# A change to a kernel

A Trainium2 kernel in raw Bass. Each change is traced through the code before it is run; then its result is given, and at the end why.

## The inputs

The reference program's inputs, by name, type and shape:

~~~text
x: float32 [3125, 128]
src: int32 [103125]
dst: int32 [103125]
edge_attr_64: float32 [103125, 64]
edge_type_64: int32 [103125]
edge_weight1: float32 [103125, 1]
node_vec1: float32 [3125, 1]
L0_gnn_query_embedding: float32 [1, 128]
L0_gnn_relation_embeddings: float32 [64, 128]
L0_gnn_Wq: float32 [256, 128]
L0_gnn_bq: float32 [128]
L0_gnn_Wk: float32 [256, 128]
L0_gnn_bk: float32 [128]
L0_gnn_Wv: float32 [128, 128]
L0_gnn_bv: float32 [128]
L0_gnn_Wo: float32 [128, 128]
L0_gnn_bo: float32 [128]
L1_gnn_W1: float32 [128, 128]
L1_gnn_a_src1: float32 [8, 16]
L1_gnn_a_dst1: float32 [8, 16]
L1_gnn_b1: float32 [128]
L1_gnn_W2: float32 [128, 128]
L1_gnn_a_src2: float32 [8, 16]
L1_gnn_a_dst2: float32 [8, 16]
L1_gnn_b2: float32 [128]
L2_gnn_Wq: float32 [128, 128]
L2_gnn_bq: float32 [128]
L2_gnn_Wk: float32 [128, 128]
L2_gnn_bk: float32 [128]
L2_gnn_Wv: float32 [128, 128]
L2_gnn_bv: float32 [128]
L2_gnn_We: float32 [64, 8]
L2_gnn_be: float32 [8]
L2_gnn_Wc1: float32 [1, 32]
L2_gnn_bc1: float32 [32]
L2_gnn_Wc2: float32 [32, 8]
L2_gnn_bc2: float32 [8]
L2_gnn_Wd1: float32 [1, 16]
L2_gnn_bd1: float32 [16]
L2_gnn_Wd2: float32 [16, 8]
L2_gnn_bd2: float32 [8]
L2_gnn_Wo: float32 [128, 128]
L2_gnn_bo: float32 [128]
L2_gnn_gamma: float32 [128]
L2_gnn_beta: float32 [128]
~~~

## The kernel

This version passes the check below. Parts that the changes do not touch are left out, as marked.

~~~python
from contextlib import ExitStack
import concourse.bass as bass
from concourse import mybir
ALU = mybir.AluOpType
ACT = mybir.ActivationFunctionType
AX = mybir.AxisListType
F32 = mybir.dt.float32
BF16 = mybir.dt.bfloat16
I32 = mybir.dt.int32
U32 = mybir.dt.uint32
P = 128
HEADS = 8
# ... lines 13 to 15 left out
RC = RUN // SLOTS
EP = 125
# ... lines 18 to 23 left out
def take(engine, semaphore, n=1):
    engine.wait_ge(semaphore, n)
    engine.sem_inc(semaphore, -n)
class Chain:
    def __init__(self, engine, semaphore):
        self.engine, self.semaphore, self.count = engine, semaphore, 0
    def mark(self, instruction):
        self.count += 1
        instruction.then_inc(self.semaphore, 1)
# ... lines 33 to 45 left out
def program(nc, a, out):
    N, D = a["x"].shape
    E = a["src"].shape[0]
    NB = -(-N // P)
    NPAD = NB * P
    TAIL = N - (NB - 1) * P
    EC = E // EP
    assert EP * EC == E and D == P
    HD = D // HEADS
# ... lines 55 to 62 stand in the diff
    JMAX = E // SLOTS + NB + 2 * RC
    V = HD + 1
    HV = HEADS * V
    W0 = D + HV
    W1 = HV + HEADS
    REC = 2 * HEADS
    TYPES = a["L0_gnn_relation_embeddings"].shape[0]
    SCALE = 1.0 / HD ** 0.5
    with ExitStack() as ctx:
        def sb(name, shape, dt=F32):
            return ctx.enter_context(nc.sbuf_tensor(name, shape, dt))
        made = {}
        def s(name):
            if name not in made:
                made[name] = ctx.enter_context(nc.semaphore(name))
            return made[name]
        def dram(name, shape, dt=F32):
            return nc.dram_tensor(name, shape, dt, kind="Internal").ap()
        rec_id = dram("rec_id", [E + RUN, 2], I32)
        rec_ft = dram("rec_ft", [E + RUN, REC])
# ... lines 83 to 88 stand in the diff
        ident = sb("ident", [P, P])
        ones = sb("ones", [P, P])
        zerob = sb("zerob", [P, P], BF16)
        zero_i = sb("zero_i", [RUN, REC], I32)
        before = sb("before", [P, P])
        iota_r = sb("iota_r", [P, P])
# ... lines 95 to 106 left out
        w_g = [sb(f"w_g{n}", [P, D + REC]) for n in range(2)]
        a_col = sb("a_col", [P, 4])
        a_blk = sb("a_blk", [P, REC])
        b_g = [sb(f"b_g{n}", [P, D]) for n in range(2)]
        w_l2 = sb("w_l2", [P, 3 * D])
        b_l2 = sb("b_l2", [P, 3 * D])
        wo2 = sb("wo2", [P, D])
        bo2 = sb("bo2", [P, D])
        gam = sb("gam", [P, D])
# ... lines 116 to 122 stand in the diff
        bc1 = sb("bc1", [P, CW])
        wc2 = sb("wc2", [P, CG * HEADS])
        bc2 = sb("bc2", [P, HEADS])
        xs = sb("xs", [P, NB, D])
        own0 = sb("own0", [P, NB, D])
# ... lines 128 to 133 stand in the diff
        dis = sb("dis", [P, NB])
        real = sb("real", [P, NB])
        padneg = sb("padneg", [P, NB])
        bounds = sb("bounds", [1, NB + 1], I32)
        rbounds = sb("rbounds", [1, NB + 1], I32)
        mvs = sb("mvs", [P, NB, 2])
# ... lines 140 to 160 left out
        stage1 = sb("stage1", [P, W1])
# ... lines 162 to 164 left out
        bank = [ctx.enter_context(nc.psum_tensor(f"bank{n}", [P, 512], F32)) for n in range(8)]
        ps_t, ps_p, ps_rel = bank[0], bank[1], bank[2:4]
        with ExitStack() as early:
            def eb(name, shape, dt=F32):
                return early.enter_context(nc.sbuf_tensor(name, shape, dt))
            dst_i = eb("dst_i", [EP, EC], I32)
            rec_i = eb("rec_i", [EP, EC, 2], I32)
            src_i = eb("src_i", [EP, EC], I32)
            typ_i = eb("typ_i", [EP, EC], I32)
            int_t = eb("int_t", [EP, EC], I32)
            dst_f = eb("dst_f", [EP, EC])
            lo = [eb(f"lo{n}", [EP, EC]) for n in range(2)]
            hi = [eb(f"hi{n}", [EP, EC]) for n in range(2)]
            oh_lo = [eb(f"oh_lo{k}", [EP, 2, CH, P], BF16) for k in range(HB)]
            oh_hi = [eb(f"oh_hi{k}", [EP, 2, CH, NB], BF16) for k in range(HB)]
# ... lines 180 to 194 left out
            before_nb = before[0:NB, 0:NB + 1]
            def bc(v, n=P):
                return v.partition_broadcast(n)
            with nc.Block() as block:
                @block.sync
                def _(sp):
# ... lines 201 to 205 left out
                    loads = [
# ... lines 207 to 215 left out
                        (w_l2[:, 0:D], a["L2_gnn_Wk"]), (w_l2[:, D:2 * D], a["L2_gnn_Wv"]), (w_l2[:, 2 * D:], a["L2_gnn_Wq"]),
                        (b_l2[:, 0:D], bc(a["L2_gnn_bk"])), (b_l2[:, D:2 * D], bc(a["L2_gnn_bv"])),
                        (b_l2[:, 2 * D:], bc(a["L2_gnn_bq"])),
                        (wo2[:], a["L2_gnn_Wo"]), (bo2[:], bc(a["L2_gnn_bo"])),
                        (gam[:], bc(a["L2_gnn_gamma"])), (bet[:], bc(a["L2_gnn_beta"])),
                        (b_ft[:, 0:HEADS], bc(a["L2_gnn_be"], 1)), (b_ft[:, HEADS:], bc(a["L2_gnn_bd2"], 1)),
# ... lines 222 to 227 stand in the diff
                    for to, of in loads:
                        sp.dma_start(to, of).then_inc(s("weights"), 16)
                        n += 16
                    sp.wait_ge(s("cleared"), 1)
                    for i in range(2):
                        sp.dma_start(we2[i * ED:(i + 1) * ED, i * HEADS:(i + 1) * HEADS], a["L2_gnn_We"]).then_inc(s("weights"), 16)
                        n += 16
                    for i in range(8):
                        sp.dma_start(wd2[i * HD:(i + 1) * HD, i * HEADS:(i + 1) * HEADS], a["L2_gnn_Wd2"]).then_inc(s("weights"), 16)
# ... lines 237 to 245 stand in the diff
                        sp.dma_start(inf[:, 0:NB - 1, 4], nv[0:(NB - 1) * P].rearrange("(b p) o -> p (b o)", p=P)).then_inc(s("weights"), 16)
                        sp.dma_start(inf[0:TAIL, NB - 1:NB, 4], nv[(NB - 1) * P:N]).then_inc(s("weights"), 16)
                    n += 32
                    sp.dma_start(rec_id[E:E + RUN], zero_i[:, 0:2]).then_inc(s("weights"), 16)
                    sp.dma_start(rec_ft[E:E + RUN], zero_i[:].bitcast(F32)).then_inc(s("weights"), 16)
                    n += 32
                    take(sp, s("rec_ready"))
                    sp.dma_start(rec_id[0:E].rearrange("(p c) w -> p c w", p=EP), rec_i[:]).then_inc(s("weights"), 16)
# ... lines 254 to 259 left out
                    sp.wait_ge(s("weights"), n)
                    sp.sem_inc(s("weights"), -n)
                    sp.sem_inc(s("weights_in"), 2)
                    sp.wait_ge(s("info_stored"), 16 * NB)
                    sp.dma_start(info[:], info_d.rearrange("(b p) w -> p b w", p=P)).then_inc(s("info_in"), 16)
                @block.gpsimd
                def _(pool):
                    ch = Chain(pool, s("pool_chain"))
                    ch.mark(pool.memset(zerob[:], 0.0))
                    ch.mark(pool.memset(zero_i[:], 0))
# ... lines 270 to 276 stand in the diff
                    ch.mark(pool.memset(head_of[:], 1.0))
                    ch.mark(pool.memset(stage0[:], 1.0))
                    ch.mark(pool.memset(own1[:], 1.0))
                    ch.mark(pool.iota(iota_r[:], [[1, P]], base=0, channel_multiplier=0, allow_small_or_imprecise_dtypes=True))
                    ch.mark(pool.iota(iota_p[:], [[0, 1]], base=0, channel_multiplier=1, allow_small_or_imprecise_dtypes=True))
                    ch.mark(pool.iota(run_at[:], [[SLOTS, RC]], base=0, channel_multiplier=0, allow_small_or_imprecise_dtypes=True))
# ... lines 283 to 286 left out
                    ch.mark(pool.affine_select(out=ident[:], in_=ones[:], pattern=[[-1, P]], compare_op=ALU.is_equal,
                                               fill=0.0, base=0, channel_multiplier=1))
                    ch.mark(pool.affine_select(out=before[:], in_=before[:], pattern=[[1, P]], compare_op=ALU.is_gt,
                                               fill=0.0, base=0, channel_multiplier=-1))
                    ch.link(pool.affine_select(out=head_of[:], in_=head_of[:], pattern=[[-HD, HEADS]], compare_op=ALU.is_ge,
                                               fill=0.0, base=0, channel_multiplier=1))
                    ch.link(pool.affine_select(out=head_of[:], in_=head_of[:], pattern=[[HD, HEADS]], compare_op=ALU.is_ge,
                                               fill=0.0, base=HD - 1, channel_multiplier=-1))
# ... lines 295 to 297 left out
                    for b in range(NB):
                        pool.indirect_dma_start(info_d, bass.IndirectOffsetOnAxis(ap=rank_i[:, b:b + 1].bitcast(U32), axis=0),
                                                inf[:, b, :], None).then_inc(s("info_stored"), 16)
                @block.vector
                def _(dve):
# ... lines 303 to 308 left out
                    for n, nodes in enumerate([dst_i, src_i]):
# ... lines 310 to 320 left out
                    with dve.Fori(0, EC // (CH * HB)) as i:
                        for k in range(HB):
                            c = i * (CH * HB) + k * CH
                            take(dve, s(f"onehot_free{k}"))
                            for n in range(2):
                                dve.tensor_tensor(oh_lo[k][:, n], iota_r[0:EP].unsqueeze(1).broadcast_to([EP, CH, P]),
                                                  lo[n][:, bass.ds(c, CH)].unsqueeze(2).broadcast_to([EP, CH, P]),
                                                  ALU.is_equal).then_inc(s(f"onehot_ready{k}"), 1)
                                dve.tensor_tensor(oh_hi[k][:, n], iota_r[0:EP, 0:NB].unsqueeze(1).broadcast_to([EP, CH, NB]),
                                                  hi[n][:, bass.ds(c, CH)].unsqueeze(2).broadcast_to([EP, CH, NB]),
                                                  ALU.is_equal).then_inc(s(f"onehot_ready{k}"), 1)
                    take(dve, s("counted"))
                    for k in range(HB):
                        take(dve, s(f"onehot_free{k}"))
                    ch.mark(dve.tensor_copy(deg[:], bank[4][:, 0:NB]))
                    ch.mark(dve.tensor_copy(inf[:, :, 2], bank[4][:, 0:NB]))
                    ch.mark(dve.tensor_copy(inf[:, :, 3], bank[5][:, 0:NB]))
# ... lines 338 to 346 left out
                    ch.link(dve.tensor_copy(tot[:], bank[6][:, NB:2 * NB]))
                    ch.link(dve.tensor_tensor_scan(cum[:], ones[:, 0:NB], tot[:], 0.0, ALU.mult, ALU.add))
                    ch.link(dve.tensor_tensor(cum[:], cum[:], tot[:], ALU.subtract))
                    ch.link(dve.tensor_tensor(inf[:, :, 1], cum[:], bank[6][:, 0:NB], ALU.add))
                    take(dve, s("keys"), 16)
                    with dve.Fori(0, NB) as b:
                        dve.tensor_scalar(greater[:], keyall[:], key[:, bass.ds(b, 1)], 0.0, ALU.is_gt, ALU.add,
                                          accum_out=rank[:, bass.ds(b, 1)]).then_inc(s("ranked"), 1)
# ... lines 355 to 358 left out
                    for n in range(2):
# ... lines 360 to 365 left out
                        dve.tensor_copy(w_t[:], bank[0][:, 0:D]).then_inc(s("wt_ready"), 1)
                        take(dve, s("wa_ready"))
                        ch.link(dve.tensor_copy(w_g[n][:, D:], bank[1][:, 0:REC]))
# ... lines 369 to 371 left out
                    ch.mark(dve.tensor_tensor(b_l0[:, 0:D], b_l0[:, 0:D], bank[7][:, 0:D], ALU.add))
                    ch.link(dve.tensor_tensor(b_l0[:, 2 * D:], b_l0[:, 2 * D:], bank[7][:, D:2 * D], ALU.add))
# ... lines 374 to 382 left out
                    ch.link(dve.tensor_reduce(blk_max[:, 0:1], bank[0][0:NB, 0:P], AX.X, ALU.max))
# ... lines 384 to 394 left out
                    ch.mark(dve.tensor_copy(bounds[:], bank[6][0:1, 0:NB + 1]))
                    ch.link(dve.tensor_copy(rbounds[:], bank[6][0:1, 32:32 + NB + 1]))
# ... lines 397 to 405 left out
                def _(act):
                    take(act, s("dis_arg"))
                    act.activation(cum[:], dis[:], ACT.Ln).then_inc(s("act_chain"), 1)
                    take(act, s("act_chain"))
                    act.activation(tot[:], cum[:], ACT.Exp, scale=-0.5).then_inc(s("dis_exp"), 1)
                @block.tensor
                def _(pe):
                    for k in range(HB):
                        pe.sem_inc(s(f"onehot_free{k}"), 1)
                    take(pe, s("consts"), 1)
                    for n in range(2):
                        pe.matmul(bank[4 + n][:, 0:NB], zerob[:], zerob[:, 0:NB], start=True, stop=False, skip_group_check=True)
                    with pe.Fori(0, EC // (CH * HB)) as i:
                        for k in range(HB):
                            take(pe, s(f"onehot_ready{k}"), 4)
                            for c in range(CH):
                                for n in range(2):
                                    last = pe.matmul(bank[4 + n][:, 0:NB], oh_lo[k][:, n, c], oh_hi[k][:, n, c],
                                                     start=False, stop=False, skip_group_check=True)
                            last.then_inc(s(f"onehot_free{k}"), 1)
                    for n in range(2):
                        last = pe.matmul(bank[4 + n][:, 0:NB], zerob[:], zerob[:, 0:NB], start=False, stop=True, skip_group_check=True)
                    last.then_inc(s("counted"), 1)
                    take(pe, s("deg_ready"))
                    pe.matmul(bank[6][:, 0:NB], before[:], deg[:], start=True, stop=True)
                    pe.matmul(bank[6][:, NB:2 * NB], ones[:], deg[:], start=True, stop=True).then_inc(s("sums_ready"), 1)
                    pe.wait_ge(s("weights_in"), 2)
                    for n in range(2):
                        take(pe, s("a_ready"))
                        pe.transpose(bank[0][:, 0:D], w_g[n][:, 0:D], ident[:]).then_inc(s("wt_psum"), 1)
                        take(pe, s("wt_ready"))
                        pe.matmul(bank[1][:, 0:REC], w_t[:], a_blk[:], start=True, stop=True).then_inc(s("wa_ready"), 1)
                    pe.matmul(bank[7][:, 0:2 * D], qe[:].broadcast_to([P, P]), w_bot[:], start=True, stop=True).then_inc(s("query_ready"), 1)
                    take(pe, s("degp_ready"))
                    pe.transpose(bank[0][0:NB, 0:P], deg[:], ident[:]).then_inc(s("degt_ready"), 1)
                    take(pe, s("blk_ready"))
                    pe.matmul(bank[6][0:1, 0:NB + 1], blk_max[:, 0:1], before_nb, start=True, stop=True)
                    pe.matmul(bank[6][0:1, 32:32 + NB + 1], blk_max[:, 1:2], before_nb, start=True, stop=True).then_inc(s("bnd_ready"), 1)
        def block_range(engine, b, table=bounds, most=JMAX):
# ... lines 445 to 491 stand in the diff
                pe.matmul(o[:, 2 * n:2 * n + 2, 0:HEADS], a_t[k][:, n], we2[:].rearrange("p (c h) -> p c h", c=2),
                          start=False, stop=True, skip_group_check=True)
            pe.matmul(o[:, 2 * pairs:, 0:HEADS], a_t[k][0:ED, pairs], we2[0:ED, 0:HEADS].unsqueeze(1),
                      start=False, stop=True, skip_group_check=True)
            for n, (c, m) in enumerate(groups):
                last = pe.matmul(o[:, c:c + m, HEADS:], h_t[k][0:m * HD, n],
# ... lines 498 to 507 stand in the diff
            act.activation(fts[k][:].rearrange("p c f -> p (c f)"), ps_f[k], ACT.Copy).then_inc(s("act_chain"), 1)
            take(act, s("act_chain"))
            act.dma_start(fts_d[:, bass.ds(t * CB, CB)], fts[k][:]).then_inc(s(f"fts_free{k}"), 16)
        with ExitStack() as mid:
            def eb(name, shape, dt=F32):
                return mid.enter_context(nc.sbuf_tensor(name, shape, dt))
# ... lines 514 to 524 left out
            with nc.Block() as block:
                @block.gpsimd
                def _(pool):
                    with pool.Fori(0, NB) as b:
                        start, end = block_range(pool, b, rbounds)
                        with pool.Fori(start, end) as r:
                            take(pool, s("run_ready"))
                            pool.indirect_dma_start(rec[:].rearrange("p s w -> p (s w)"), None, rec_id,
                                                    bass.IndirectOffsetOnAxis(ap=at_i[:].bitcast(U32), axis=0)).then_inc(s("run_in"), 16)
                    for b in range(NB):
                        pool.indirect_dma_start(xs[:, b, :], None, a["x"],
                                                bass.IndirectOffsetOnAxis(ap=permx[:, b:b + 1].bitcast(U32), axis=0)).then_inc(s("x_in"), 16)
                    pool.wait_ge(s("x_in"), 16 * NB)
                @block.vector
                def _(dve):
# ... lines 540 to 542 left out
                    with dve.Fori(0, NB) as b:
                        start, end = block_range(dve, b, rbounds)
                        ch.mark(dve.tensor_copy(left[:], info[:, bass.ds(b, 1), 2]))
                        ch.link(dve.tensor_copy(at_f[:], info[:, bass.ds(b, 1), 1]))
                        ch.close()
                        with dve.Fori(start, end) as r:
# ... lines 549 to 559 left out
                            ch.mark(dve.tensor_scalar(el_i[:, :, 0:SLOTS], src_f[:].rearrange("p (c s) -> p c s", s=SLOTS),
                                                      float(NPAD - 1), None, ALU.add))
                            ch.mark(dve.tensor_scalar(left[:], left[:], -float(RUN), None, ALU.add))
                            ch.link(dve.tensor_scalar(at_f[:], at_f[:], float(RUN), None, ALU.add))
                            dve.sem_inc(s("el_ready"), 1)
                            ch.close()
# ... lines 566 to 602 stand in the diff
                    with sp.Fori(0, NB) as b:
                        start, end = block_range(sp, b, bounds, JMAX - RC)
                        with sp.Fori(start, end, RC) as j:
                            take(sp, s("el_ready"))
                            sp.dma_start(el_idx[bass.ds(j, RC)].rearrange("j p s -> p j s"), el_i[:]).then_inc(s("el_stored"), 16)
                            sp.dma_start(el_msk[bass.ds(j, RC)].rearrange("j p s -> p j s"), el_m[:]).then_inc(s("el_stored"), 16)
                            for h in range(2):
                                sp.dma_start(el_typ[bass.ds(j, RC), h].rearrange("j p s -> p j s"), el_t[:, :, h]).then_inc(s("el_stored"), 16)
# ... lines 611 to 618 left out
        feat = sb("feat", [P, SLOTS, REC])
        ft = sb("ft", [P, SLOTS, REC])
# ... lines 621 to 631 left out
        def dve_rsqrt(dve, ch, v, to, make_v, t, one_column=True):
# ... lines 633 to 642 left out
        def dve_layernorm(dve, ch, x, to, relu=True):
# ... lines 644 to 649 left out
        def pe_project(pe, w, n):
            take(pe, s("hid_ready"))
            pe.transpose(ps_t[:, 0:P], hid[:], ident[:]).then_inc(s("hid_turned"), 1)
# ... lines 653 to 661 left out
        def dve_table(dve, ch, b, number):
            ch.link(dve.tensor_copy(stage_i[:], perm[:, bass.ds(b, 1)]))
            dve.sem_inc(s("table_ready"), 1)
        def blk(t, b, c0, c1):
            return t[:, bass.ds(b, 1), c0:c1].rearrange("p o c -> p (o c)")
# ... lines 667 to 669 left out
        def dve_to_l0(dve, ch, b, wait):
            ch.link(dve.tensor_scalar(hid[:], blk(xs, b, 0, D), mvs[:, bass.ds(b, 1), 0], rstds[:, bass.ds(b, 1)], ALU.subtract, ALU.mult))
# ... lines 672 to 675 left out
            ch.mark(dve.tensor_tensor(stage0[:, D:].rearrange("p (h v) -> p h v", h=HEADS)[:, :, 0:HD],
                                      heads(ps_p[:, D:2 * D]), heads(b_l0[:, D:2 * D]), ALU.add))
            ch.link(dve.tensor_copy(stage_i[:], perm[:, bass.ds(b, 1)]))
# ... lines 679 to 681 left out
        def dve_to_conv(dve, ch, b, wait, number):
            dve_project(dve, ch)
            ch.mark(dve.tensor_copy(blk(own1, b, 0, HV).rearrange("p (h v) -> p h v", h=HEADS)[:, :, 0:HD], heads(ps_p[:, 0:D])))
            ch.link(dve.tensor_copy(blk(own1, b, HV, HV + REC), ps_p[:, D:D + REC]))
            wait()
            ch.mark(dve.tensor_scalar(stage1[:, HV:W1], blk(own1, b, HV, W1), padneg[:, bass.ds(b, 1)], None, ALU.add))
            ch.mark(dve.tensor_copy(stage1[:, 0:HV], blk(own1, b, 0, HV)))
            dve_table(dve, ch, b, number)
        def dve_softmax_mean(dve, ch, state, eps):
            by_head = state.rearrange("p (h v) -> p h v", h=HEADS)
            ch.link(dve.tensor_scalar(den[:], by_head[:, :, HD], eps, None, ALU.add))
            ch.link(dve.reciprocal(den[:], den[:]))
            ch.link(dve.tensor_tensor(heads(tmp[:]), by_head[:, :, 0:HD], den[:].unsqueeze(2).broadcast_to([P, HEADS, HD]), ALU.mult))
# ... lines 695 to 725 left out
        def act_after_conv3(act):
            take(act, s("logits_ready"))
            act.activation(tmp2[:], tmp[:], ACT.Exp, accum_out=col[:, 1:2]).then_inc(s("act_chain"), 1)
            take(act, s("act_chain"))
            act.activation(col[:, 2:3], col[:, 1:2], ACT.Ln).then_inc(s("log_sum"), 1)
        def after_l2(dve, ch, b, wait):
# ... lines 732 to 734 left out
            ch.link(dve.tensor_tensor(heads(hid[:]), heads(blk(own2, b, D, 2 * D)), den[:].unsqueeze(2).broadcast_to([P, HEADS, HD]), ALU.mult))
# ... lines 736 to 744 left out
            ch.link(dve.tensor_scalar(stage2[:], hid[:], dis[:, bass.ds(b, 1)], None, ALU.mult))
            ch.mark(dve.tensor_copy(blk(own0, b, 0, D), stage2[:]))
            dve_table(dve, ch, b, 5)
        def after_l3(dve, ch, b, wait):
            ch.link(dve.tensor_scalar(tmp[:], land2[0][:, HALF, :], dis[:, bass.ds(b, 1)], None, ALU.mult))
# ... lines 750 to 752 left out
        def slots(ap, n):
            return ap.unsqueeze(1).broadcast_to([P, n, ap.shape[1]])
# ... lines 755 to 761 left out
        def act_weights(act):
            take(act, s("shifted"))
            act.activation(sc[:, SLOTS, :], top[:], ACT.Copy)
            act.activation(wt[:], sh[:], ACT.Exp).then_inc(s("exped"), 1)
        def dve_weigh(dve, ch):
            ch.link(dve.tensor_tensor(prod[:].rearrange("p s (h v) -> p s h v", h=HEADS),
                                      work[:, :, 0:HV].rearrange("p s (h v) -> p s h v", h=HEADS),
                                      wt[:].unsqueeze(3).broadcast_to([P, S1, HEADS, V]), ALU.mult))
# ... lines 770 to 775 left out
        def dve_mask(dve, ch):
            ch.link(dve.tensor_tensor(now, now, msk[:].unsqueeze(2).broadcast_to([P, SLOTS, HEADS]), ALU.add))
            dve.sem_inc(s("msk_free"), 1)
        def chunk_l0(dve, ch, b, j, landed):
# ... lines 780 to 788 left out
        def chunk_conv(dve, ch, b, j, landed):
# ... lines 790 to 794 left out
        def chunk_l2(dve, ch, b, j, landed):
# ... lines 796 to 802 left out
            ch.link(dve.tensor_tensor(now, now, slots(cons[:, bass.ds(b, 1), :].rearrange("p o c -> p (o c)"), SLOTS), ALU.mult))
# ... lines 804 to 809 left out
        def chunk_l3(dve, ch, b, j, landed):
            for h in range(2):
                dve.wait_ge(landed[h], 16 * HALF * (j + 1))
                ch.link(dve.tensor_reduce(land2[1 - h][:, HALF, :], land2[h][:].rearrange("p s c -> p c s"), AX.X, ALU.add))
                dve.sem_inc(s(f"rows_free{h}"), 1)
        def act_onehot(act):
            take(act, s("typ_in"), 32)
            act.activation(typ_d[:], typ[:], ACT.Square, bias=neg_p[:]).then_inc(s("act_chain"), 1)
            take(act, s("act_chain"))
            act.sem_inc(s("typ_free"), 1)
            take(act, s("onehot_free"))
            act.activation(onehot[:].rearrange("t p s -> t (p s)"), typ_d[:], ACT.Relu, bias=1.0, scale=-1.0).then_inc(s("act_chain"), 1)
            take(act, s("act_chain"))
            act.sem_inc(s("onehot_in"), 1)
        def act_copy_l0(act, n, landed):
            take(act, s("work_free"))
            for h in range(2):
                act.wait_ge(landed[h], 16 * HALF * (n + 1))
                act.activation(work[:, h * HALF:(h + 1) * HALF, 0:HV], land0[h][:, :, D:W0], ACT.Copy).then_inc(s(f"rows_free{h}"), 1)
        def act_copy_conv(act, n, landed):
            take(act, s("work_free"))
            for h in range(2):
                act.wait_ge(landed[h], 16 * HALF * (n + 1))
                act.activation(work[:, h * HALF:(h + 1) * HALF, :], land1[h][:], ACT.Copy).then_inc(s("act_chain"), 1)
                take(act, s("act_chain"))
                act.sem_inc(s(f"rows_free{h}"), 1)
                act.sem_inc(s("copied"), 1)
        def act_copy_l2(act, n, landed):
            take(act, s("work_free"))
            for h in range(2):
                act.wait_ge(landed[h], 16 * HALF * (n + 1))
                act.activation(work[:, h * HALF:(h + 1) * HALF, 0:D], land2[h][:, 0:HALF, :], ACT.Copy).then_inc(s("act_chain"), 1)
                take(act, s("act_chain"))
# ... lines 843 to 845 left out
            act.activation(ft[:], feat[:], ACT.Copy).then_inc(s("act_chain"), 1)
            take(act, s("act_chain"))
# ... lines 848 to 862 left out
        def scatter(pool, stage, target, rows=P):
            take(pool, s("table_ready"))
            pool.indirect_dma_start(target, bass.IndirectOffsetOnAxis(ap=stage_i[0:rows].bitcast(U32), axis=0),
                                    stage[0:rows], None).then_inc(s("table_stored"), 16)
        with nc.Block() as block:
            @block.gpsimd
            def _(pool):
                with pool.Fori(0, NB) as b:
                    scatter(pool, stage0, table[0])
                pool.wait_ge(s("table_stored"), 16 * NB)
            @block.vector
            def _(dve):
# ... lines 875 to 877 left out
                ch.link(dve.tensor_tensor(nodes, wc1[:].unsqueeze(1).broadcast_to([P, NB, CW]),
                                          info[:, :, 4:5].broadcast_to([P, NB, CW]), ALU.mult))
                ch.link(dve.tensor_tensor(nodes, nodes, bc1[:].unsqueeze(1).broadcast_to([P, NB, CW]), ALU.add))
# ... lines 881 to 892 left out
                ch.link(dve.tensor_tensor(c_z[:], bank[4][:, 0:NB * HEADS].rearrange("p (b h) -> p b h", h=HEADS),
                                          bc2[:].unsqueeze(1).broadcast_to([P, NB, HEADS]), ALU.add))
# ... lines 895 to 904 left out
                with dve.Fori(1, NB) as b:
# ... lines 906 to 908 left out
            def _(act):
                take(act, s("c_hid_turned"))
                act.activation(c_t[:, 0:4 * P], bank[2][:, 0:4 * P], ACT.Copy)
                act.activation(c_t[:, 4 * P:], bank[3][:, 0:(NG - 4) * P], ACT.Copy).then_inc(s("c_copied"), 1)
                take(act, s("c_arg"))
                act.activation(c_e[:], c_z[:], ACT.Exp, scale=-1.0).then_inc(s("c_exp"), 1)
            @block.tensor
            def _(pe):
                take(pe, s("c_hid_ready"))
                for g in range(NG):
                    last = pe.transpose(bank[2 + g // 4][:, (g % 4) * P:(g % 4 + 1) * P],
                                        c_hid[:, g * CG:(g + 1) * CG, :].rearrange("p b w -> p (b w)"), ident[:])
                last.then_inc(s("c_hid_turned"), 1)
                take(pe, s("c_copied"))
                for g in range(NG):
                    last = pe.matmul(bank[4][:, g * CG * HEADS:(g + 1) * CG * HEADS], c_t[:, g * P:(g + 1) * P], wc2[:], start=True, stop=True)
                last.then_inc(s("c_z_ready"), 1)
                with pe.Fori(0, NB) as b:
# ... lines 927 to 933 stand in the diff
                first_chunk, end = block_range(pool, b)
                with pool.Fori(first_chunk, end) as j:
                    for h in range(2):
                        take(pool, s(f"idx_in{h}"), 16)
                        take(pool, s(f"rows_free{h}"), frees)
                        for k in range(HALF):
                            pool.indirect_dma_start(rows[h][:, k, :], None, source,
                                                    bass.IndirectOffsetOnAxis(ap=idx[h][:, k:k + 1].bitcast(U32), axis=0)).then_inc(landed[h], 16)
                    if features:
                        take(pool, s("first_in"), 16)
                        take(pool, s("feat_free"))
                        pool.indirect_dma_start(feat[:].rearrange("p s f -> p (s f)"), None, rec_ft,
                                                bass.IndirectOffsetOnAxis(ap=first[:, 0:1].bitcast(U32), axis=0)).then_inc(s("feat_in"), 16)
            with nc.Block() as block:
                @block.sync
                def _(sp):
                    if mask:
                        sp.sem_inc(s("msk_free"), 1)
                    if types:
                        sp.sem_inc(s("typ_free"), 1)
                    def loads(j, gathered):
                        def one(t, c0, c1):
                            return t[bass.ds(j, 1), :, c0:c1].rearrange("j p s -> p (j s)")
                        for h in range(2):
                            gathered(landed[h], 16 * HALF)
                            sp.dma_start(idx[h][:], one(el_idx, h * HALF, (h + 1) * HALF)).then_inc(s(f"idx_in{h}"), 16)
                            if features and h == 0:
                                gathered(s("feat_in"), 16)
                                sp.dma_start(first[:], one(el_idx, SLOTS, SLOTS + 2)).then_inc(s("first_in"), 16)
                        if types:
                            take(sp, s("typ_free"))
                            for h in range(2):
                                sp.dma_start(typ[h * TYPES:(h + 1) * TYPES],
                                             el_typ[bass.ds(j, 1), h].rearrange("j p s -> (j p s)").partition_broadcast(TYPES)).then_inc(s("typ_in"), 16)
# ... lines 968 to 971 left out
                    loads(0, lambda semaphore, each: None)
                    with sp.Fori(1, chunks) as j:
                        loads(j, lambda semaphore, each: sp.wait_ge(semaphore, j * each))
                    if mask:
                        take(sp, s("msk_free"))
                    if types:
                        take(sp, s("typ_free"))
                @block.gpsimd
                def _(pool):
                    gathers(pool, 0)
                    with pool.Fori(1, NB) as b:
# ... lines 983 to 987 left out
                def _(dve):
# ... lines 989 to 991 left out
                    if features:
                        dve.sem_inc(s("feat_free"), 1)
                    if copies:
                        dve.sem_inc(s("work_free"), 1)
                    with dve.Fori(0, NB) as b:
                        start(dve, ch, b)
                        ch.close()
                        first_chunk, end = block_range(dve, b)
                        with dve.Fori(first_chunk, end) as j:
                            chunk(dve, ch, b, j, landed)
# ... lines 1002 to 1006 left out
                    if features:
                        take(dve, s("feat_free"))
                    if copies:
                        take(dve, s("work_free"))
                if act_copy:
                    @block.scalar
                    def _(act):
                        def step(j):
                            if types:
# ... lines 1016 to 1045 stand in the diff
                    def _(pe):
                        def make_k(n):
                            take(pe, s("onehot_in"))
                            for h in range(2):
                                mine = slice(h * TYPES, (h + 1) * TYPES)
                                take(pe, s(f"rel_free{h}"))
                                for k in range(HALF):
                                    last = pe.matmul(ps_rel[h][:, k * D:(k + 1) * D], onehot[mine, :, k], rel[mine],
                                                     start=k == 0, stop=False, skip_group_check=True)
                                if h:
                                    last.then_inc(s("onehot_free"), 1)
                                pe.wait_ge(landed[h], 16 * HALF * (n + 1))
                                pe.matmul(ps_rel[h][:].rearrange("p (s d) -> p s d", d=D), ident[:], rows[h][:, :, 0:D],
# ... lines 1059 to 1062 left out
                        if types:
                            pe.sem_inc(s("onehot_free"), 1)
                            for h in range(2):
                                pe.sem_inc(s(f"rel_free{h}"), 1)
                            make_k(0)
                        with pe.Fori(0, NB - 1) as b:
                            if types:
# ... lines 1070 to 1085 stand in the diff
                                take(pe, s(f"rel_free{h}"))
        def pe_l0(pe):
            pe_project(pe, wo0[:], D)
            pe_project(pe, w_g[0][:], D + REC)
        def pe_conv(pe):
            pe_project(pe, w_g[1][:], D + REC)
# ... lines 1092 to 1100 stand in the diff
                  lambda pe: pe_project(pe, wo2[:], D), stage2, table[5], mask=True, features=True, copies=True)
        edge_pass(5, land2, table[5], start_l3, chunk_l3, after_l3, None, None, None, stage2, out)
INPUTS = ["x", "src", "dst", "edge_attr_64", "edge_type_64", "edge_weight1", "node_vec1"]
INPUTS += ["L0_gnn_" + n for n in "query_embedding relation_embeddings Wq bq Wk bk Wv bv Wo bo".split()]
INPUTS += ["L1_gnn_" + n for n in "W1 a_src1 a_dst1 b1 W2 a_src2 a_dst2 b2".split()]
INPUTS += ["L2_gnn_" + n for n in "Wq bq Wk bk Wv bv We be Wc1 bc1 Wc2 bc2 Wd1 bd1 Wd2 bd2 Wo bo gamma beta".split()]
# ... lines 1107 to 1120 left out
~~~

## The check

Each version is built for the chip and then run in the instruction-level simulator with its race detector on. The run must end, and the outputs must be finite and agree with the reference within bounds. A version can fail by a data race, a semaphore race, a deadlock, NaN or inf, wrong values, a read of memory that it has not written, or a refusal by the build. The simulator fills memory that was never written with NaN and refuses most reads of bytes that still belong to an earlier tile. The race detector takes semaphore waits and drains, with what follows from them, as order. Queue order serves between TensorE's matmuls and transposes, except in the row-tile case below; on another engine it does not order a compute instruction's write after an earlier compute instruction's read, whatever the distance. It also counts as data races, when nothing orders them, two engines on one PSUM bank and 32-partition quadrant, reads included; two matmuls from different row tiles of one tiling mode into one bank and quadrant; and two Pool instructions in which different Q7 cores both read or both write the same 16 partitions, the cores being counted from each operand's start partition. A wait on an engine's compute instruction covers its earlier compute instructions. Most reads of SBUF or PSUM bytes last written under another tensor's name are refused, padding included.

## Change 1, to the kernel above

~~~diff
--- before.py
+++ after.py
@@ -55,8 +55,8 @@
     ED = a["edge_attr_64"].shape[1]
     CH, HB = 5, 3
     CB = 11
-    FEARLY = EC // CB - NB
-    assert EC % (CH * HB) == 0 and EC % CB == 0 and FEARLY % 2 == 0
+    FEARLY = EC // CB - 2 * NB
+    assert EC % (CH * HB) == 0 and EC % CB == 0 and FEARLY % 2 == 1
     CW = a["L2_gnn_Wc1"].shape[1]
     CG = P // CW
     NG = -(-NB // CG)
@@ -83,6 +83,7 @@
         el_idx = dram("el_idx", [JMAX, P, 12], I32)
         el_msk = dram("el_msk", [JMAX, P, SLOTS])
         el_typ = dram("el_typ", [JMAX, 2, P, HALF])
+        dist_t = dram("dist_t", [EC, EP])
         keyrow = dram("keyrow", [NPAD])
         info_d = dram("info_d", [NPAD, 8])
         table = [dram(f"table{n}", [NPAD, w]) for n, w in enumerate([W0, W1, W1, W1, D, D])]
@@ -116,7 +117,7 @@
         bet = sb("bet", [P, D])
         we2 = sb("we2", [P, REC])
         wd2 = sb("wd2", [P, 8 * HEADS])
-        wd1 = sb("wd1", [CB, CB * HD])
+        wd1 = sb("wd1", [P, 1])
         bd1 = sb("bd1", [P, 1])
         b_ft = sb("b_ft", [1, REC])
         wc1 = sb("wc1", [P, CW])
@@ -128,6 +129,7 @@
         own1 = sb("own1", [P, NB, HV + REC])
         own2 = sb("own2", [P, NB, 3 * D])
         cons = sb("cons", [P, NB, HEADS])
+        dist = sb("dist", [EP, EC])
         info = sb("info", [P, NB, 8])
         perm = sb("perm", [P, NB], I32)
         permx = sb("permx", [P, NB], I32)
@@ -222,6 +224,8 @@
                         (wc1[:], bc(a["L2_gnn_Wc1"].rearrange("a b -> (a b)"))), (bc1[:], bc(a["L2_gnn_bc1"])),
                         (bc2[:], bc(a["L2_gnn_bc2"])),
                     ]
+                    loads += [(wd1[i * HD:(i + 1) * HD], a["L2_gnn_Wd1"].rearrange("a d -> d a")) for i in range(8)]
+                    loads += [(dist[:], a["edge_weight1"].rearrange("(p c) o -> p (c o)", p=EP))]
                     loads += [(bd1[i * HD:(i + 1) * HD], a["L2_gnn_bd1"].rearrange("(d o) -> d o", o=1)) for i in range(8)]
                     loads += [(a_col[:, n:n + 1], a[f"L1_gnn_{w}"].rearrange("h (d o) -> (h d) o", o=1))
                               for n, w in enumerate(["a_src1", "a_dst1", "a_src2", "a_dst2"])]
@@ -237,9 +241,6 @@
                         n += 16
                     for i in range(CG):
                         sp.dma_start(wc2[i * CW:(i + 1) * CW, i * HEADS:(i + 1) * HEADS], a["L2_gnn_Wc2"]).then_inc(s("weights"), 16)
-                        n += 16
-                    for i in range(CB):
-                        sp.dma_start(wd1[i:i + 1, i * HD:(i + 1) * HD], a["L2_gnn_Wd1"]).then_inc(s("weights"), 16)
                         n += 16
                     nv = a["node_vec1"]
                     with nc.allow_non_contiguous_dma(reason="one word per node"):
@@ -270,7 +271,6 @@
                     ch.mark(pool.memset(inf[:], 0.0))
                     ch.mark(pool.memset(we2[:], 0.0))
                     ch.mark(pool.memset(wd2[:], 0.0))
-                    ch.mark(pool.memset(wd1[:], 0.0))
                     ch.mark(pool.memset(wc2[:], 0.0))
                     ch.mark(pool.memset(ones[:], 1.0))
                     ch.mark(pool.memset(before[:], 1.0))
@@ -445,47 +445,40 @@
             return (engine.value_load(table[0:1, bass.ds(b, 1)], min_val=0, max_val=most),
                     engine.value_load(table[0:1, bass.ds(b + 1, 1)], min_val=1, max_val=most))
         attr = [sb(f"attr{k}", [EP, CB * ED]) for k in range(2)]
-        dist = [sb(f"dist{k}", [EP, CB]) for k in range(2)]
+        near = [sb(f"near{k}", [P, 2, EP]) for k in range(2)]
+        turn = sb("turn", [P, EP])
         a_t = [sb(f"a_t{k}", [P, 6, EP]) for k in range(2)]
-        d_t = [sb(f"d_t{k}", [CB, EP]) for k in range(2)]
         h_t = [sb(f"h_t{k}", [P, 2, EP]) for k in range(2)]
         fts = [sb(f"fts{k}", [EP, CB, REC]) for k in range(2)]
         ps_a = [bank[2:4], bank[6:8]]
-        ps_h = [bank[4][:, 2 * k * EP:2 * (k + 1) * EP] for k in range(2)]
         ps_f = [bank[5][0:EP, k * CB * REC:(k + 1) * CB * REC] for k in range(2)]
         pairs = CB // 2
         groups = [(g, min(8, CB - g)) for g in range(0, CB, 8)]
         assert pairs == 5 and CB % 2 == 1 and len(groups) == 2
         attr_d = a["edge_attr_64"].rearrange("(p c) f -> p (c f)", p=EP)
-        dist_d = a["edge_weight1"].rearrange("(p c) o -> p (c o)", p=EP)
         fts_d = rec_ft[0:E].rearrange("(p c) f -> p c f", p=EP)
         def act_attr_load(act, k, t):
             act.dma_start(attr[k][:], attr_d[:, bass.ds(t * (CB * ED), CB * ED)]).then_inc(s(f"attr_in{k}"), 16)
-            act.dma_start(dist[k][:], dist_d[:, bass.ds(t * CB, CB)]).then_inc(s(f"attr_in{k}"), 16)
+            for n, (c, m) in enumerate(groups):
+                act.dma_start(near[k][0:m * HD, n], dist_t[bass.ds(t * CB + c, m)].unsqueeze(1).broadcast_to([m, HD, EP])).then_inc(s(f"near_in{k}"), 16)
         def pe_turn_edges(pe, k):
-            take(pe, s(f"attr_in{k}"), 32)
+            take(pe, s(f"attr_in{k}"), 16)
             for n in range(pairs):
                 pe.transpose(ps_a[k][n // 4][:, (n % 4) * EP:(n % 4 + 1) * EP], attr[k][:, n * 2 * ED:(n + 1) * 2 * ED], ident[0:EP, 0:EP])
-            pe.transpose(ps_a[k][1][0:ED, EP:2 * EP], attr[k][:, pairs * 2 * ED:], ident[0:EP, 0:EP])
-            pe.transpose(ps_a[k][1][0:CB, 2 * EP:3 * EP], dist[k][:], ident[0:EP, 0:EP]).then_inc(s(f"attr_t{k}"), 1)
+            pe.transpose(ps_a[k][1][0:ED, EP:2 * EP], attr[k][:, pairs * 2 * ED:], ident[0:EP, 0:EP]).then_inc(s(f"attr_t{k}"), 1)
         def act_copy_turned(act, k):
+            take(act, s(f"near_in{k}"), 32)
+            act.activation(h_t[k][:, 0], near[k][:, 0], ACT.Relu, bias=bd1[:], scale=wd1[:])
+            m = groups[1][1] * HD
+            act.activation(h_t[k][0:m, 1], near[k][0:m, 1], ACT.Relu, bias=bd1[0:m], scale=wd1[0:m])
             take(act, s(f"attr_t{k}"))
-            act.activation(d_t[k][:], ps_a[k][1][0:CB, 2 * EP:3 * EP], ACT.Copy)
             act.activation(a_t[k][:, 0:4].rearrange("p n e -> p (n e)"), ps_a[k][0][:, 0:4 * EP], ACT.Copy)
             act.activation(a_t[k][:, 4], ps_a[k][1][:, 0:EP], ACT.Copy)
-            act.activation(a_t[k][0:ED, 5], ps_a[k][1][0:ED, EP:2 * EP], ACT.Copy).then_inc(s(f"t_copied{k}"), 1)
-        def pe_hidden(pe, k):
+            act.activation(a_t[k][0:ED, 5], ps_a[k][1][0:ED, EP:2 * EP], ACT.Copy).then_inc(s("act_chain"), 1)
+            take(act, s("act_chain"))
+            act.sem_inc(s(f"t_copied{k}"), 1)
+        def pe_features(pe, k):
             take(pe, s(f"t_copied{k}"))
-            for n, (c, m) in enumerate(groups):
-                last = pe.matmul(ps_h[k][0:m * HD, n * EP:(n + 1) * EP], wd1[:, c * HD:(c + m) * HD], d_t[k][:], start=True, stop=True)
-            last.then_inc(s(f"hdn_t{k}"), 1)
-        def act_hidden(act, k):
-            take(act, s(f"hdn_t{k}"))
-            act.activation(h_t[k][:, 0], ps_h[k][:, 0:EP], ACT.Relu, bias=bd1[:])
-            m = groups[1][1] * HD
-            act.activation(h_t[k][0:m, 1], ps_h[k][0:m, EP:2 * EP], ACT.Relu, bias=bd1[0:m]).then_inc(s(f"h_copied{k}"), 1)
-        def pe_features(pe, k):
-            take(pe, s(f"h_copied{k}"))
             o = ps_f[k].rearrange("p (c f) -> p c f", f=REC)
             pe.matmul(o, ones[0:1, 0:EP], b_ft[:].unsqueeze(1).broadcast_to([1, CB, REC]), start=True, stop=False, skip_group_check=True)
             for n in range(pairs):
@@ -498,10 +491,6 @@
                                  wd2[0:m * HD, 0:m * HEADS].rearrange("p (c h) -> p c h", c=m),
                                  start=False, stop=True, skip_group_check=True)
             last.then_inc(s(f"ft_ready{k}"), 1)
-        def pe_step_features(pe):
-            pe_turn_edges(pe, 0)
-            pe_hidden(pe, 0)
-            pe_features(pe, 0)
         def act_store_features(act, k, t):
             take(act, s(f"ft_ready{k}"))
             take(act, s(f"fts_free{k}"), 16)
@@ -566,37 +555,49 @@
                     take(dve, s("el_free"))
                 @block.scalar
                 def _(act):
+                    for n in range(0, EC, P):
+                        m = min(P, EC - n)
+                        take(act, s("dist_turned"))
+                        act.activation(turn[0:m], bank[4][0:m, 0:EP], ACT.Copy).then_inc(s("act_chain"), 1)
+                        take(act, s("act_chain"))
+                        act.sem_inc(s("turn_copied"), 1)
+                        act.dma_start(dist_t[n:n + m], turn[0:m]).then_inc(s("turn_stored"), 16)
+                        take(act, s("turn_stored"), 16)
                     def step(k, t, ahead=True, load=True):
-                        if load:
-                            act_attr_load(act, k, t + 2)
-                        act_hidden(act, k)
                         if ahead:
                             act_copy_turned(act, 1 - k)
                         act_store_features(act, k, t)
+                        if load:
+                            act_attr_load(act, k, t + 2)
                     for k in range(2):
                         act.sem_inc(s(f"fts_free{k}"), 16)
                         act_attr_load(act, k, k)
                     act_copy_turned(act, 0)
-                    with act.Fori(0, FEARLY // 2 - 1) as i:
+                    with act.Fori(0, (FEARLY - 3) // 2) as i:
                         for k in range(2):
                             step(k, 2 * i + k)
-                    step(0, FEARLY - 2, load=False)
-                    step(1, FEARLY - 1, ahead=False, load=False)
+                    step(0, FEARLY - 3)
+                    step(1, FEARLY - 2, load=False)
+                    step(0, FEARLY - 1, ahead=False, load=False)
                     for k in range(2):
                         take(act, s(f"fts_free{k}"), 16)
                 @block.tensor
                 def _(pe):
+                    for n in range(0, EC, P):
+                        m = min(P, EC - n)
+                        if n:
+                            take(pe, s("turn_copied"))
+                        pe.transpose(bank[4][0:m, 0:EP], dist[:, n:n + m], ident[0:EP, 0:EP]).then_inc(s("dist_turned"), 1)
+                    take(pe, s("turn_copied"))
                     def step(k, ahead=True):
-                        pe_hidden(pe, k)
                         if ahead:
                             pe_turn_edges(pe, 1 - k)
                         pe_features(pe, k)
                     pe_turn_edges(pe, 0)
-                    with pe.Fori(0, FEARLY // 2 - 1) as i:
+                    with pe.Fori(0, (FEARLY - 1) // 2) as i:
                         for k in range(2):
                             step(k)
-                    step(0)
-                    step(1, ahead=False)
+                    step(0, ahead=False)
                 @block.sync
                 def _(sp):
                     sp.sem_inc(s("el_free"), 1)
@@ -927,7 +928,7 @@
                     pe_project(pe, w_l0[:], 3 * D)
         def edge_pass(number, rows, source, start, chunk, after, act_copy, act_after, pe_after, stage, target,
                       types=False, mask=False, features=False, copies=False, frees=1,
-                      makes_features=False):
+                      makes_features=None):
             landed = [ctx.enter_context(nc.semaphore(f"rows_in{number}{h}")) for h in range(2)]
             before_this = NB * (number + 1)
             def gathers(pool, b):
@@ -1016,30 +1017,41 @@
                                 act_onehot(act)
                             act_weights(act)
                             act_copy(act, j + 1, landed)
-                        def block_end(b):
+                        def features(b, before=True):
+                            if before:
+                                act_store_features(act, 0, makes_features + b - 1)
+                            act_copy_turned(act, 0)
+                        if types:
+                            act_onehot(act)
+                        act_copy(act, 0, landed)
+                        if makes_features:
+                            act.sem_inc(s("fts_free0"), 16)
+                            act_attr_load(act, 0, makes_features)
+                            first_chunk, end = block_range(act, 0)
+                            with act.Fori(first_chunk, end) as j:
+                                step(j)
+                            features(0, before=False)
+                        with act.Fori(1 if makes_features else 0, NB - 1) as b:
+                            if makes_features:
+                                act_attr_load(act, 0, makes_features + b)
+                            first_chunk, end = block_range(act, b)
+                            with act.Fori(first_chunk, end) as j:
+                                step(j)
                             if act_after:
                                 act_after(act)
                             if makes_features:
-                                act_attr_load(act, 0, FEARLY + b)
-                                act_copy_turned(act, 0)
-                                act_hidden(act, 0)
-                                act_store_features(act, 0, FEARLY + b)
+                                features(b)
                         if makes_features:
-                            act.sem_inc(s("fts_free0"), 16)
-                        if types:
-                            act_onehot(act)
-                        act_copy(act, 0, landed)
-                        with act.Fori(0, NB - 1) as b:
-                            first_chunk, end = block_range(act, b)
-                            with act.Fori(first_chunk, end) as j:
-                                step(j)
-                            block_end(b)
+                            act_attr_load(act, 0, makes_features + NB - 1)
                         first_chunk, end = block_range(act, NB - 1)
                         with act.Fori(first_chunk, end - 1) as j:
                             step(j)
                         act_weights(act)
-                        block_end(NB - 1)
+                        if act_after:
+                            act_after(act)
                         if makes_features:
+                            features(NB - 1)
+                            act_store_features(act, 0, makes_features + NB - 1)
                             take(act, s("fts_free0"), 16)
                 if pe_after:
                     @block.tensor
@@ -1070,16 +1082,20 @@
                                 first_chunk, end = block_range(pe, b)
                                 with pe.Fori(first_chunk, end) as j:
                                     make_k(j + 1)
+                            if makes_features:
+                                pe_turn_edges(pe, 0)
                             pe_after(pe)
                             if makes_features:
-                                pe_step_features(pe)
+                                pe_features(pe, 0)
                         if types:
                             first_chunk, end = block_range(pe, NB - 1)
                             with pe.Fori(first_chunk, end - 1) as j:
                                 make_k(j + 1)
+                        if makes_features:
+                            pe_turn_edges(pe, 0)
                         pe_after(pe)
                         if makes_features:
-                            pe_step_features(pe)
+                            pe_features(pe, 0)
                         if types:
                             take(pe, s("onehot_free"))
                             for h in range(2):
@@ -1092,9 +1108,9 @@
         edge_pass(0, land0, table[0], start_l0, chunk_l0, after_l0, act_copy_l0, None, pe_l0, stage1, table[1],
                   types=True, mask=True, copies=True, frees=2)
         edge_pass(1, land1, table[1], start_conv, chunk_conv, after_conv(0), act_copy_conv, None, pe_conv,
-                  stage1, table[2], copies=True, makes_features=True)
+                  stage1, table[2], copies=True, makes_features=FEARLY)
         edge_pass(2, land1, table[2], start_conv, chunk_conv, after_conv(1), act_copy_conv, None, pe_conv,
-                  stage1, table[3], copies=True)
+                  stage1, table[3], copies=True, makes_features=FEARLY + NB)
         edge_pass(3, land1, table[3], start_conv, chunk_conv, after_conv(2), act_copy_conv, act_after_conv3,
                   lambda pe: pe_project(pe, w_l2[:], 3 * D), stage2, table[4], copies=True)
         edge_pass(4, land2, table[4], start_l2, chunk_l2, after_l2, act_copy_l2, None,
~~~

### Trace

1. The diff, in order.
   - `FEARLY = EC // CB - 2 * NB`, asserted odd; DRAM `dist_t [EC, EP]`; `wd1` becomes `[P, 1]`; `dist [EP, EC]` becomes persistent.
   - Early loads: eight for `wd1` and one for `dist`. The eleven block-diagonal `wd1` loads and the `wd1` memset go.
   - Feature helpers: `near0/1`, `turn` and `near_in{k}` are added. `d_t`, `ps_h`, `pe_hidden`, `act_hidden`, `hdn_t{k}` and `h_copied{k}` go. Relu now runs on `near` with scale `wd1`, and `pe_features` waits on `t_copied{k}`.
   - Mid block: transposes through bank 4 into `turn` and `dist_t` (`dist_turned`, `turn_copied`, `turn_stored`). `step` becomes copy, store, load, with odd-length loops.
   - `edge_pass`: `makes_features` becomes a start index, and passes 1 and 2 each make NB feature chunks.

2. Early loads. Does `n` still match the increments? The list loop adds 16 per entry, so the nine new entries are counted. In the `wc2` loop one `n += 16` remains after the deletion. The eight `wd1` loads write 8 * 16 = 128 partitions, so without the memset no byte stays unwritten. `sp.wait_ge(s("weights"), n)` covers `dist` as well.

3. Relu's meaning. Partition g*HD+d of `near[k][:, n]` receives row `t*CB + c + g`, repeated HD times. `wd1` and `bd1` at that partition hold entry d. That equals the former product of `wd1` and `d_t`. Group 0 fills 128 partitions; group 1 fills 3 * 16 = 48, and only `[0:m]` is read. ScalarE takes a `[P,1]` scale and bias by the Trainium skill's ScalarE page, so the operands are legal. The destination is `[m*HD, EP]` and the source `[m, HD, EP]`: element counts agree (128*125 = 8*16*125), but whether the builder wants equal dims is not settled by the printed lines. That stays a smaller doubt.

4. The table `dist_t`. At n = 0, PE transposes into `bank[4][0:128, 0:125]`, ACT copies to `turn`, and `take(act, s("act_chain"))` precedes the store. `take(act, s("turn_stored"), 16)` then precedes both the next overwrite of `turn` and every `near` load, all issued by ACT. PE's next write of bank 4 follows `take(pe, s("turn_copied"))`, and the last count is consumed after the loop. The first bank 4 writer sits in a new Block, after DVE's `deg` copies. Chunk rows reach at most `EC - 1`, since the last t is `EC // CB - 1`. This part closes.

5. Reuse of `near`, `attr`, `h_t` and `a_t` in the mid block. `act_attr_load(act, k, t + 2)` overwrites `near[k]`, last read by ACT's Relu for t. `act_copy_turned` now ends with `take(act, s("act_chain"))`, and a wait on its last activation covers the earlier ones. `attr[k]` was released by `take(act, s(f"attr_t{k}"))`. `h_t[1-k]` for t+1 is rewritten after the prior step's store took `ft_ready{1-k}` for t-1. These close.

6. Trip counts with F = FEARLY odd. ACT runs (F-3)/2 pairs and then chunks F-3, F-2, F-1, which is F stores. PE runs (F-1)/2 pairs and then one step, which is F features. Loads: 0 and 1 first, then t+2 for t = 0..F-3, reaching F-1. Every `attr_in` and `near_in` count is met, so no hang appears.

7. Bank 5. `ps_f = [bank[5][0:EP, k * CB * REC:...]]` puts both k values in bank 5, on partitions 0 to 124, hence in the same quadrants. The Trainium skill's PSUM page says that a TensorE write and a ScalarE read of one bank and quadrant collide even at disjoint columns. What keeps PE's features(t+1) away from ACT's read in store(t)?
   - In the old code, `pe_features` waited on `h_copied{k}`, which `act_hidden` for t+1 raised after store(t). Those waits were removed with the block.
   - First trip now: ACT does copy(1), store(0), load(2). PE does turn(1), features(0), turn(2), features(1). Turn(2) needs `take(pe, s(f"attr_in{k}"), 16)` from load(2), issued after store(0)'s activation passed `act_chain`. So features(1) follows the read of chunk 0.
   - Middle trip t: features(t+1) comes after turn(t+2) on PE, which waits for load(t+2), issued after store(t). The order holds through the load.

8. Bank 5 at the tail. ACT's `step(0, FEARLY - 3)` does copy(F-2), store(F-3), load(F-1). `step(1, FEARLY - 2, load=False)` does copy(F-1), then store(F-2). PE's last looped step does turn(F-1), features(F-2), and `step(0, ahead=False)` does features(F-1) only. No turn(F) stands between them.
   - features(F-1) starts after `take(pe, s("t_copied0"))`, raised by `act.sem_inc(s(f"t_copied{k}"), 1)` in copy(F-1). That increment comes before store(F-2).
   - store(F-2) takes `ft_ready1`, raised by features(F-2), then reads `ps_f[1]` in bank 5.
   - Could another wait order them? features(F-1) takes only `t_copied0`. Its issue after features(F-2) on PE says nothing about ACT's read. ACT's read waits only on `ft_ready1` and `fts_free1`, neither of which follows features(F-1). No path exists in either direction.
   The suspicion holds: PE writes `bank[5]` columns of k = 0 while ACT may read the columns of k = 1. The two waits release the engines at nearly the same point.

9. The edge passes use only k = 0. At b = 0, ACT does load(0), then copy without a store. For b > 0, `features(b)` stores chunk b-1 and then copies chunk b, so `t_copied0` comes after the bank 5 read and PE's features(b) is ordered. ACT's copies read banks 2 and 3 before `t_copied0`, and PE's next turn into them follows `pe_features`. After the last block the extra store drains. `fts_free0` starts at 16, is taken and returned per store, and is taken at the end. Pass 1 covers FEARLY to FEARLY+NB-1, and pass 2 the next NB, to `EC // CB - 1`. These close.

10. Weighing. Data flow, counts and the table are sound. The mid block's tail lost the edge that kept the two halves of bank 5 apart, because the replacement order runs through a load that the last steps omit. The missing order is there on every schedule. The only doubt met earlier is the DMA's dims in step 3. The forecast is a PSUM bank conflict on `bank[5]` between PE's last mid-block features and ACT's copy of chunk F-2, reported as a data race.

Verdict before the run: it fails with a data race (chance of passing: 5 in 100).

### Result

The version failed with a data race.

~~~text
PsumBankConflict: PSUM bank conflict (core 0): Activation READ(bank5) and the earlier PE WRITE(bank5) both use PSUM bank 5, partitions 0-31, and nothing orders them: the earlier instruction is PE instruction #2045 and engine Activation is only synchronized with PE instructions through #2037.
Prior Instruction I-1139 :  PE Matmult out=[dt.float32@bank5_set+8:[[512, 125], [16, 8], [1, 8]]] in=[dt.float32@wd2_set:[[64, 128], [1, 64]], dt.float32@h_t0_set:[[250, 128], [1, 125]]] start_tensor_calc=False stop_tensor_calc=True tile_size=(128, 128) tile_position=(0, 0) 
Current Instruction I-1038 : ACT Activation out=[dt.float32@fts1_set:[[176, 125], [1, 176]]] in=[dt.float32@bank5_set+176:[[512, 125], [1, 176]], 0, 1, 0] func=ActivationFunctionType.Copy  update:S[act_chain]++1
~~~

## Trying a fix

Step 8 found it: PE #2045 (I-1139, `h_t0`, `bank5_set+8`) is features(F-1); ACT's I-1038 (`bank5_set+176`, `fts1`) is store(F-2). Synchronization reaches only #2037. The repair must finish that read before raising `t_copied0`; the tail's inner order supplies this without another semaphore.

~~~diff
--- before.py
+++ after.py
@@ -578,5 +578,6 @@
                             step(k, 2 * i + k)
                     step(0, FEARLY - 3)
-                    step(1, FEARLY - 2, load=False)
+                    act_store_features(act, 1, FEARLY - 2)
+                    act_copy_turned(act, 0)
                     step(0, FEARLY - 1, ahead=False, load=False)
                     for k in range(2):
~~~

ACT takes `act_chain` after reading bank 5, then raises `t_copied0`, so features(F-1) follows the read. No cycle arises: features(F-2) needs only copy(F-2) and, through turn(F-1), load(F-1), both issued earlier. Every count stays the same, and `h_t0` was released by store(F-3). The remaining risk is a fault in the edge passes, which the early stop may have hidden; step 9 makes that small. Chance of passing: 88 in 100.

The patched version passed the check.

The pass bears out that the tail lacked an order between the read of half 1 and features(F-1). The read need not come before `t_copied0`, as the try said; it is enough that a wait makes it end before features(F-1) writes the bank. The check found no second fault in the edge passes; the patched version was not run on a chip. It cures the fault. It gives up letting the Relus and copies for chunk F-1 run while PE makes the features of chunk F-2. A separate semaphore, raised after the read and taken before the last `pe_features`, would also serve.

## Why change 1 failed

The deciding rule is in the message and on the Trainium skill's PSUM page: bank and quadrant count, not address. That page measured `PSUM_COLLISION` for TensorE writes against ScalarE reads at disjoint columns, so overlap on a chip harms too (not run). In the passing kernel `pe_features` waited on `h_copied{k}`, which `act_hidden` raised for the next chunk after the previous store.

The trace in hindsight. Step 8 decided it, building on step 7: the loop's order runs through the next load, and the final steps have none. The message confirms the pair that step 8 named. Step 3's doubt about the DMA dims is settled as far as the build and simulator go, since the patched version keeps that DMA and passes. Its pass also agrees with steps 4, 6 and 9 on the table, counts and edge passes.

To carry over. When a change removes a handshake between two engines and the two buffer halves share a PSUM bank and quadrant, find the wait that now separates one half's read from the other's write. Then recheck it in the peeled last steps, where the load or turn that carried the order is omitted.
